# A change to a kernel

A Trainium2 kernel in raw Bass. Each change is traced through the code before it is run; then its result is given, and at the end why.

## The kernel

This version passes the check below. Parts that the changes do not touch are left out, as marked.

~~~python
from contextlib import ExitStack
import concourse.bass as bass
from concourse import mybir
from concourse.alu_op_type import AluOpType as ALU
F32 = mybir.dt.float32
I32 = mybir.dt.int32
BF16 = mybir.dt.bfloat16
ACT = mybir.ActivationFunctionType
AX_X = mybir.AxisListType.X
P = 128
BIG = 1.0e30
SLOPE = 0.2
EPS = 1e-5
ROUND = 12582912.0
class Signal:
    def __init__(self, sem):
        self.sem, self.value = sem, 0
    def after(self, instruction, n=1):
        instruction.then_inc(self.sem, n)
        self.value += n
        return self.sem, self.value
def wait(engine, *marks):
    for sem, value in marks:
        engine.wait_ge(sem, value)
def edge_network(nc, t, out):
    N, F = t["x"].shape
    L = t["src"].shape[1]
    NB = -(-N // P)
    NP = NB * P
    CHUNKS = L
    FULL, REST = N // P, N % P
    G = 16
    RING = 3
    W = F + 2
    groups = [(j, min(j + G, L)) for j in range(0, L, G)]
    vector, scalar, tensor, pool, sync = nc.vector, nc.scalar, nc.tensor, nc.gpsimd, nc.sync
    CB = -(-CHUNKS // P)
    BL = CB * P
    WINDOWS = NP + P
    P_compact = nc.dram_tensor("P_compact", (WINDOWS, F), F32).ap()
    rank_rows = nc.dram_tensor("rank_rows", (2, P * BL), BF16).ap()
    first_ranks = nc.dram_tensor("first_ranks", (1, P * CB), I32).ap()
    Q_table = nc.dram_tensor("Q_table", (NP, F), F32).ap()
    H_table = nc.dram_tensor("H_table", (NP, W), F32).ap()
    run_max = nc.dram_tensor("run_max", (P * L, F), F32).ap()
    WR = 2
    run_sum = nc.dram_tensor("run_sum", (P * L, W), F32).ap()
    carry_sum = nc.dram_tensor("carry_sum", (P, W), F32).ap()
    ad_edges = nc.dram_tensor("ad_edges", (P * L, 1), F32).ap()
    with ExitStack() as ctx:
        def sb(name, shape, dt=F32):
            return ctx.enter_context(nc.sbuf_tensor(name, shape, dt))
        def signal(name):
            return Signal(ctx.enter_context(nc.semaphore(name)))
        def nodes(flat, width):
            return flat[:, 0:NB * width].rearrange("p (k f) -> p k f", f=width)
        ident, tri, ones = sb("ident", [P, P]), sb("tri", [P, P]), sb("ones", [P, P])
        shift, wrap, iota_row = sb("shift", [P, P]), sb("wrap", [P, P]), sb("iota_row", [P, P])
        iota_i, iota_col_i = sb("iota_i", [P, P], I32), sb("iota_col_i", [P, 1], I32)
        next_i, next_n = sb("next_i", [P, NB], I32), sb("next_n", [P, NB])
        x_sb = sb("x_sb", [P, NB, F])
        turned = sb("turned", [P, NP])
        tab_flat = sb("tab_flat", [P, NB * W])
        tab = tab_flat[:, :].rearrange("p (k f) -> p k f", f=W)
        ring_a, ring_b = sb("ring_a", [P, NB * W]), sb("ring_b", [P, NB * W])
        src_i, dst_i = sb("src_i", [P, L], I32), sb("dst_i", [P, L], I32)
        srcT_i = src_i
        neg_wide, ad_wide = sb("neg_wide", [P, BL]), sb("ad_wide", [P, BL])
        neg, ad_exp = neg_wide[:, 0:L], ad_wide[:, 0:L]
        chunk_dst, rank = ad_wide[:, :].bitcast(I32), neg_wide
        fresh, pair = sb("fresh", [P, BL]), sb("pair", [P, 2, BL], BF16)
        before = sb("before", [P, 1], I32)
        first_rank, first_rank_i = sb("first_rank", [P, CB]), sb("first_rank_i", [P, CB], I32)
        total, iota_col = sb("total", [P, 2]), sb("iota_col", [P, 1])
        first_row = sb("first_row", [1, P * CB], I32)
        onto, scanned = sb("onto", [P, 2, 512]), sb("scanned", [P, 2, 512])
        weights = {n: sb(n, [P, w]) for n, w in (
            ("W1", F), ("W2a", F), ("W2b", F), ("Wpq", 2 * F), ("W3", F), ("Wt", F))}
        conv_w = [sb(f"conv_w{c}", [P, W]) for c in range(2)]
        b1_col = sb("b1_col", [P, 1])
        att_cols = [sb(f"att{c}", [P, 2]) for c in range(2)]
        bias = {n: sb(n + "_rows", [P, F]) for n in ("b2", "b3", "c1", "c2")}
        NC13 = -(-CHUNKS // P)
        cf_i, cf_part = sb("cf_i", [P, NC13], I32), sb("cf_part", [P, 2, NC13], I32)
        cf_f = sb("cf_f", [P, 2, NC13])
        onehot = sb("onehot", [P, 2, P])
        small = {n: sb(n, [P, NB]) for n in (
            "cnt", "base", "cfle", "row_f", "ends", "starts", "empty", "negE", "negC", "s0", "s1", "s2", "s3",
            "mean", "rstd", "ad", "rmax", "mfin")}
        row_i, end_i, pe_i, start_i, place_i = (sb(n, [P, NB], I32) for n in ("row_i", "end_i", "pe_i", "start_i", "place_i"))
        zero_tile = sb("zero_tile", [P, W])
        rows = {n: sb("r_" + n, [P, P]) for n in ("dfirst", "dlast", "link", "ra", "adl", "rs", "ma", "ms", "l", "cc")}
        state, state_shift = sb("state", [P, P]), sb("state_shift", [P, 3, P])
        carry_sb = sb("carry_sb", [P, W])
        dcol = sb("dcol", [P, 2])
# ... lines 96 to 100 left out
        ps = [ctx.enter_context(nc.psum_tensor(f"ps{i}", [P, 512], F32)) for i in range(8)]
        vec, act, pe, gp = signal("vec"), signal("act"), signal("pe"), signal("gp")
        loads = {n: signal("ld_" + n) for n in ("x", "w", "edges", "cf", "chunks", "firsts", "rows", "ad", "adx")}
        stores = {n: signal("st_" + n) for n in ("tabs", "compact0", "pscatter", "ranks", "h", "carry", "zero", "adscatter", "out", "run")}
# ... lines 105 to 108 left out
        zeroed = gp.after(pool.memset(x_sb[:, NB - 1, :], 0.0))
        wait(sync, zeroed)
        x_in = t["x"][0:FULL * P, :].rearrange("(k p) f -> p k f", p=P)
        loads["x"].after(sync.dma_start(x_sb[:, 0:FULL, :], x_in), 16)
        x_ready = loads["x"].after(sync.dma_start(x_sb[0:REST, FULL, :], t["x"][FULL * P:N, :]), 16)
        ld = loads["w"]
        W2 = t["W2"]
        for dst, srcap in (
            (weights["W1"][:, :], t["W1"]), (weights["W2a"][:, :], W2[0:F, :]), (weights["W2b"][:, :], W2[F:2 * F, :]),
            (weights["W3"][:, :], t["W3"]), (conv_w[0][:, 0:F], t["C1"]), (conv_w[1][:, 0:F], t["C2"]),
            (b1_col[:, :], t["b1"].rearrange("(p a) -> p a", a=1)),
            (att_cols[0][:, 0:1], t["as1"].rearrange("(p a) -> p a", a=1)),
            (att_cols[0][:, 1:2], t["ad1"].rearrange("(p a) -> p a", a=1)),
            (att_cols[1][:, 0:1], t["as2"].rearrange("(p a) -> p a", a=1)),
            (att_cols[1][:, 1:2], t["ad2"].rearrange("(p a) -> p a", a=1)),
        ) + tuple((bias[n][:, :], t[k].rearrange("(a f) -> a f", a=1).broadcast_to([P, F]))
                  for n, k in (("b2", "b2"), ("b3", "b3"), ("c1", "cb1"), ("c2", "cb2"))):
            w_ready = ld.after(scalar.dma_start(dst, srcap), 16)
        edges_ready = loads["edges"].after(sync.dma_start(dst_i[:, :], t["dst"]), 16)
        srcT_ready = loads["firsts"].after(sync.dma_start(srcT_i[:, :], t["srcT"]), 16)
        flat_dst = t["dst"].rearrange("p l -> (p l)").rearrange("(c e) -> c e", e=P)
        padded = gp.after(pool.memset(cf_i[:, :], NP + P))
        wait(sync, padded)
        with nc.allow_non_contiguous_dma(reason="one value of every 128, once"):
            for k in range(NC13):
                n = min(P, CHUNKS - k * P)
                cf_ready = loads["cf"].after(sync.dma_start(cf_i[0:n, k:k + 1], flat_dst[k * P:k * P + n, 0:1]), 16)
        m = gp.after(pool.memset(zero_tile[:, :], 0.0))
        wait(scalar, m)
        for k in range(0, WINDOWS, P):
            compact_zeroed = stores["compact0"].after(scalar.dma_start(P_compact[k:k + P, :], zero_tile[:, 0:F]), 16)
        blank = gp.after(pool.memset(chunk_dst, N))
        gp_before = gp.after(pool.memset(before[:, :], -1))
        wait(sync, blank, gp_before)
        flat = t["dst"].rearrange("p l -> (p l)")
        full, rest = P * L // BL, P * L % BL
        loads["chunks"].after(sync.dma_start(chunk_dst[0:full, :], flat[0:full * BL].rearrange("(p l) -> p l", l=BL)), 16)
        loads["chunks"].after(sync.dma_start(chunk_dst[full:full + 1, 0:rest], flat[full * BL:].rearrange("(a l) -> a l", a=1)), 16)
        with nc.allow_non_contiguous_dma(reason="one value for each partition, once"):
            chunks_ready = loads["chunks"].after(sync.dma_start(
                before[1:full + 1, :], flat[0:full * BL].rearrange("(p l) -> p l", l=BL)[:, BL - 1:BL]), 16)
        gp.after(pool.memset(ident[:, :], 0.0))
        gp.after(pool.memset(ones[:, :], 1.0))
        gp.after(pool.memset(tri[:, :], 1.0))
        gp.after(pool.memset(shift[:, :], 0.0))
        made = gp.after(pool.memset(wrap[:, :], 0.0))
        wait(pool, made)
        for m, op, fill, base, step, cm in ((ident, ALU.not_equal, 1.0, 0, -1, 1), (tri, ALU.is_ge, 0.0, 0, 1, -1),
                                            (shift, ALU.not_equal, 1.0, 1, -1, 1), (wrap, ALU.not_equal, 1.0, 1 - P, -1, 1)):
# ... lines 158 to 161 left out
        consts = gp.after(pool.iota(next_i[:, :], pattern=[[P, NB]], base=1, channel_multiplier=1))
        wait(vector, consts, w_ready, cf_ready, edges_ready)
# ... lines 164 to 166 left out
        vec.after(vector.tensor_tensor(weights["Wpq"][:, 0:F], weights["W2a"][:, :], weights["W2b"][:, :], ALU.subtract))
        folded = vec.after(vector.tensor_copy(weights["Wpq"][:, F:2 * F], weights["W2b"][:, :]))
# ... lines 169 to 173 left out
        for k in range(NC13):
            wait(vector, m, *([used] if used else []))
            vec.after(vector.tensor_scalar(onehot[:, 0, :], iota_row[:, :], cf_f[:, 0, k:k + 1], None, ALU.is_equal))
            hot = vec.after(vector.tensor_scalar(onehot[:, 1, 0:NB], iota_row[:, 0:NB], cf_f[:, 1, k:k + 1], None, ALU.is_equal))
            wait(tensor, hot)
            used = pe.after(tensor.matmul(ps[0][:, 0:NB], lhsT=onehot[:, 0, :], rhs=onehot[:, 1, 0:NB],
                                          start=(k == 0), stop=(k == NC13 - 1)))
        wait(vector, used)
        m = vec.after(vector.tensor_copy(small["cnt"][:, :], ps[0][:, 0:NB]))
        def count_up(o, values, ready):
            wait(tensor, ready)
            pe.after(tensor.matmul(ps[1][:, 0:NB], lhsT=tri[:, :], rhs=values, start=True, stop=True))
            m = pe.after(tensor.matmul(ps[2][:, 0:NB], lhsT=ones[:, :], rhs=values, start=True, stop=True))
            wait(vector, m)
            m = vec.after(vector.tensor_copy(small["s0"][:, :], ps[2][:, 0:NB]))
            wait(vector, m)
            m = vec.after(vector.tensor_tensor_scan(small["base"][:, :], ones[:, 0:NB], small["s0"][:, :], 0.0, ALU.mult, ALU.add))
            wait(vector, m)
            m = vec.after(vector.tensor_tensor(small["base"][:, :], small["base"][:, :], small["s0"][:, :], ALU.subtract))
            wait(vector, m)
            return vec.after(vector.tensor_tensor(o, ps[1][:, 0:NB], small["base"][:, :], ALU.add))
        m = count_up(small["cfle"][:, :], small["cnt"][:, :], m)
        wait(vector, m)
        m = vec.after(vector.tensor_scalar(small["row_f"][:, :], small["cfle"][:, :], -1.0, 0.0, ALU.add, ALU.max))
        wait(vector, m)
        m = vec.after(vector.tensor_copy(row_i[:, :], small["row_f"][:, :]))
        wait(pool, m)
        dst_rows = ring_a[:, :].bitcast(I32)[:, 0:NP].rearrange("p (k e) -> p k e", e=P)
        for k in range(NB):
            m = loads["rows"].after(pool.indirect_dma_start(
                out=dst_rows[:, k, :], out_offset=None, in_=flat_dst,
                in_offset=bass.IndirectOffsetOnAxis(ap=row_i[:, k:k + 1], axis=0)), 16)
        wait(vector, chunks_ready)
        vec.after(vector.tensor_tensor(fresh[:, 1:BL], chunk_dst[:, 1:BL], chunk_dst[:, 0:BL - 1], ALU.not_equal))
        m2 = vec.after(vector.tensor_tensor(fresh[:, 0:1], chunk_dst[:, 0:1], before[:, :], ALU.not_equal))
        wait(vector, m2)
        vec.after(vector.tensor_scalar(pair[:, 1, :], fresh[:, :], -BIG, None, ALU.mult))
        m2 = vec.after(vector.tensor_tensor_scan(rank[:, :], ones[:, 0:1].to_broadcast([P, BL]), fresh[:, :], 0.0, ALU.mult, ALU.add))
        wait(vector, m2)
        m2 = vec.after(vector.tensor_copy(total[:, 0:1], rank[:, BL - 1:BL]))
        wait(tensor, m2)
        m2 = pe.after(tensor.matmul(ps[3][:, 0:1], lhsT=tri[:, :], rhs=total[:, 0:1], start=True, stop=True))
        wait(vector, m2)
        m2 = vec.after(vector.tensor_tensor(total[:, 1:2], ps[3][:, 0:1], total[:, 0:1], ALU.subtract))
        wait(vector, m2)
        firsts = rank[:, :].rearrange("p (c e) -> p c e", e=P)[:, :, 0]
        m2 = vec.after(vector.tensor_copy(first_rank[:, :], firsts))
# ... lines 221 to 223 left out
        m2 = vec.after(vector.tensor_scalar(first_rank_i[:, :], first_rank[:, :], total[:, 1:2], -1.0, ALU.add, ALU.add))
        wait(sync, m2)
        stores["ranks"].after(sync.dma_start(rank_rows.rearrange("s (p l) -> p s l", p=P), pair[:, :, :]), 16)
        ranks_stored = stores["ranks"].after(sync.dma_start(first_ranks.rearrange("a (p c) -> p (a c)", p=P), first_rank_i[:, :]), 16)
        wait(sync, ranks_stored)
        firsts_ready = loads["firsts"].after(sync.dma_start(first_row[:, :], first_ranks), 16)
        wait(vector, m)
        below = ring_a[:, 0:NP].rearrange("p (k e) -> p k e", e=P)
        m = vec.after(vector.tensor_tensor(below, dst_rows, next_n[:, :].unsqueeze(2).to_broadcast([P, NB, P]), ALU.is_lt))
        wait(vector, m)
        m = vec.after(vector.tensor_reduce(small["s0"][:, :], below, AX_X, ALU.add))
        wait(vector, m)
        m = ends_ready = vec.after(vector.scalar_tensor_tensor(out=small["ends"][:, :], in0=small["row_f"][:, :], scalar=float(P),
                                                  in1=small["s0"][:, :], op0=ALU.mult, op1=ALU.add))
        rows_free = m
        wait(tensor, m)
        tensor.matmul(ps[1][:, 0:NB], lhsT=shift[:, :], rhs=small["ends"][:, :], start=True, stop=False)
        m = pe.after(tensor.matmul(ps[1][:, 1:NB], lhsT=wrap[:, :], rhs=small["ends"][:, 0:NB - 1], start=False, stop=True))
# ... lines 242 to 244 left out
        s = small
        def chain(instructions):
            mark = None
            for make in instructions:
                mark = vec.after(make())
                wait(vector, mark)
            return mark
        index_ready = chain([
            lambda: vector.tensor_tensor(s["empty"][:, :], s["ends"][:, :], s["starts"][:, :], ALU.is_equal),
            lambda: vector.tensor_scalar(s["negE"][:, :], s["empty"][:, :], -BIG, None, ALU.mult),
            lambda: vector.scalar_tensor_tensor(out=s["s0"][:, :], in0=s["empty"][:, :], scalar=1.0e6, in1=s["starts"][:, :],
                                                op0=ALU.mult, op1=ALU.add),
            lambda: vector.tensor_copy(start_i[:, :], s["s0"][:, :]),
            lambda: vector.tensor_scalar(s["s0"][:, :], s["ends"][:, :], -1.0, 0.0, ALU.add, ALU.max),
            lambda: vector.tensor_copy(end_i[:, :], s["s0"][:, :]),
            lambda: vector.tensor_scalar(s["s1"][:, :], s["s0"][:, :], 0.5, 1.0 / L, ALU.add, ALU.mult),
            lambda: vector.tensor_scalar(s["s1"][:, :], s["s1"][:, :], -0.5, ROUND, ALU.add, ALU.add),
            lambda: vector.tensor_scalar(s["s1"][:, :], s["s1"][:, :], -ROUND, None, ALU.add),
            lambda: vector.tensor_copy(pe_i[:, :], s["s1"][:, :]),
            lambda: vector.scalar_tensor_tensor(out=s["s0"][:, :], in0=s["s1"][:, :], scalar=float(L), in1=s["starts"][:, :],
                                                op0=ALU.mult, op1=ALU.is_le),
# ... lines 266 to 282 left out
        dcol_ready = vec.after(vector.tensor_copy(dcol[:, 1:2], dst_i[:, L - 1:L]))
        def spread(column, bank):
            return pe.after(tensor.matmul(bank, lhsT=column.to_broadcast([P, P]), rhs=ident[:, :], start=True, stop=True))
        wait(tensor, dcol_ready, rank_index)
        spread(dcol[:, 0:1], ps[0][:, 0:P])
        m = spread(dcol[:, 1:2], ps[1][:, 0:P])
# ... lines 289 to 299 left out
        def turn(source, ready):
            wait(tensor, ready)
            free = {}
            for q, k0 in enumerate(range(0, NB, 4)):
                bank, ks = ps[6 + q % 2], range(k0, min(k0 + 4, NB))
                if q % 2 in free:
                    wait(tensor, free[q % 2])
                for k in ks:
                    mark = pe.after(tensor.transpose(bank[:, (k - k0) * P:(k - k0 + 1) * P], source[:, k, 0:F], ident[:, :]))
                wait(scalar, mark)
                n = len(ks) * P
                free[q % 2] = act.after(scalar.activation(turned[:, k0 * P:k0 * P + n], bank[:, 0:n], ACT.Copy))
            return free[q % 2]
        turned_x = turn(x_sb, x_ready)
        wait(tensor, w_ready, turned_x)
        free = {}
        for q, c0 in enumerate(range(0, NP, 512)):
            n = min(512, NP - c0)
            b = 2 + q % 2
            if b in free:
                wait(tensor, free[b])
            mark = pe.after(tensor.matmul(ps[b][:, 0:n], lhsT=weights["W1"][:, :], rhs=turned[:, c0:c0 + n], start=True, stop=True))
            wait(scalar, mark)
            free[b] = act.after(scalar.activation(turned[:, c0:c0 + n], ps[b][:, 0:n], ACT.Identity, bias=b1_col[:, 0:1]))
        h_ready = free[b]
        wait(tensor, h_ready, folded)
        p_stage, q_stage = nodes(tab_flat, F), nodes(ring_b, F)
        free = {}
        for q, k0 in enumerate(range(0, NB, 2)):
            ks = range(k0, min(k0 + 2, NB))
            b = 4 + q % 2
            if b in free:
                wait(tensor, free[b])
            for i, k in enumerate(ks):
                mark = pe.after(tensor.matmul(ps[b][:, i * 256:(i + 1) * 256], lhsT=turned[:, k * P:(k + 1) * P],
                                              rhs=weights["Wpq"][:, :], start=True, stop=True))
            wait(vector, mark)
            n = len(ks)
            both = ps[b][:, 0:n * 256].rearrange("p (k s f) -> p k s f", s=2, f=F)
            vec.after(vector.tensor_tensor(p_stage[:, k0:k0 + n, :], both[:, :, 0, :],
                                           bias["b2"][:, :].unsqueeze(1).to_broadcast([P, n, F]), ALU.add))
            free[b] = vec.after(vector.tensor_copy(q_stage[:, k0:k0 + n, :], both[:, :, 1, :]))
        pq_ready = free[b]
        wait(sync, pq_ready)
        tables_stored = stores["tabs"].after(sync.dma_start(Q_table.rearrange("(k p) f -> p k f", p=P), q_stage), 16)
        wait(pool, pq_ready, rank_index, compact_zeroed)
# ... lines 346 to 352 left out
        o_ring = ring_b[:, 0:RING * G * F].rearrange("p (s g f) -> p s g f", s=RING, f=F)
        wait(pool, tables_stored)
        wait(sync, p_scattered, firsts_ready, pq_ready)
        wait(scalar, tables_stored)
        quads = [(g, a, min(4, j1 - j0 - a)) for g, (j0, j1) in enumerate(groups) for a in range(0, j1 - j0, 4)]
        last_of = {g: i for i, (g, a, n) in enumerate(quads)}
        placed, relued, multiplied, scan_done, turned_back, evacuated, stored = {}, {}, {}, {}, {}, {}, {}
        gathered, windowed = {}, {}
        def gather_q(g):
            j0, j1 = groups[g]
            slot = g % RING
            if g >= RING:
                wait(pool, placed[last_of[g - RING]])
            for j in range(j0, j1):
                gathered[g] = q_sem[slot].after(pool.indirect_dma_start(
                    out=q_ring[:, slot, j - j0, :], out_offset=None, in_=Q_table,
                    in_offset=bass.IndirectOffsetOnAxis(ap=srcT_i[:, j:j + 1], axis=0)), 16)
        def load_windows(g):
            j0, j1 = groups[g]
            slot = g % WR
            if g >= WR:
                wait(sync, placed[last_of[g - WR]], scan_done[last_of[g - WR]])
            b = b_sem[slot].after(sync.dma_start(
                b_ring[:, slot, :, 0:(j1 - j0) * P],
                rank_rows[:, j0 * P:j1 * P].unsqueeze(0).to_broadcast([P, 2, (j1 - j0) * P])), 16)
            for j in range(j0, j1, 4):
                n = min(4, j1 - j)
                _, at = nc.values_load_multi_w_load_instructions(first_row[0:1, j:j + n], engines=[sync.engine],
                                                                 min_val=0, max_val=WINDOWS - P)
                for i in range(n):
                    w = w_sem[slot].after(sync.dma_start(w_ring[:, slot, j + i - j0, :], P_compact[bass.ds(at[i], P), :]), 16)
            windowed[g] = (w, b)
        def stage_a(i):
            g, a, n = quads[i]
            b = i % 2
            if i >= 2:
                wait(vector, placed[i - 2])
            wait(vector, windowed[g][1])
            hot = vec.after(vector.tensor_scalar(onto[:, b, 0:n * P], b_ring[:, g % WR, 0, a * P:(a + n) * P],
                                                 iota_col[:, 0:1], None, ALU.is_equal))
            if i >= 2:
                wait(tensor, relued[i - 2])
            wait(tensor, gathered[g], windowed[g][0], hot)
            for c in range(n):
                piece = ps[b][:, c * P:(c + 1) * P]
                pe.after(tensor.matmul(piece, lhsT=q_ring[:, g % RING, a + c, :], rhs=ident[:, :], start=True, stop=False))
                placed[i] = pe.after(tensor.matmul(piece, lhsT=w_ring[:, g % WR, a + c, :], rhs=onto[:, b, c * P:(c + 1) * P],
                                                   start=False, stop=True))
            if i >= 2:
                wait(scalar, multiplied[i - 2])
            wait(scalar, placed[i])
            relued[i] = act.after(scalar.activation(m1T[:, b, 0:n * P], ps[b][:, 0:n * P], ACT.Relu))
        def stage_b(i):
            g, a, n = quads[i]
            b = i % 2
            if i >= 2:
                wait(tensor, scan_done[i - 2])
            wait(tensor, relued[i])
            multiplied[i] = pe.after(tensor.matmul(ps[2 + b][:, 0:n * P], lhsT=weights["W3"][:, :], rhs=m1T[:, b, 0:n * P],
                                                   start=True, stop=True))
            if i >= 2:
                wait(vector, turned_back[i - 2])
            if i >= 1:
                wait(vector, scan_done[i - 1])
            wait(vector, multiplied[i])
            initial = scanned[:, 1 - b, quads[i - 1][2] * P - 1:quads[i - 1][2] * P] if i else 0.0
            scan_done[i] = vec.after(vector.tensor_tensor_scan(
                scanned[:, b, 0:n * P], b_ring[:, g % WR, 1, a * P:(a + n) * P], ps[2 + b][:, 0:n * P], initial, ALU.add, ALU.max))
        def stage_c(i):
            g, a, n = quads[i]
            b, slot = i % 2, g % RING
            if i >= 2:
                wait(tensor, evacuated[i - 2])
            wait(tensor, scan_done[i])
            for c in range(n):
                turned_back[i] = pe.after(tensor.transpose(ps[4 + b][:, c * P:(c + 1) * P], scanned[:, b, c * P:(c + 1) * P], ident[:, :]))
            if a == 0 and g >= RING:
                wait(scalar, stored[g - RING])
            wait(scalar, turned_back[i])
            evacuated[i] = act.after(scalar.activation(o_ring[:, slot, a:a + n, :],
                                                       ps[4 + b][:, 0:n * P].rearrange("p (c f) -> p c f", f=F), ACT.Copy))
            if i == last_of[g]:
                j0, j1 = groups[g]
                wait(sync, evacuated[i])
                stored[g] = s_sem[slot].after(sync.dma_start(
                    run_max.rearrange("(c p) f -> p c f", p=P)[:, j0:j1, :], o_ring[:, slot, 0:j1 - j0, :]), 16)
        wait(pool, srcT_ready)
        load_windows(0)
        for i in range(len(quads) + 2):
# ... lines 442 to 446 left out
            if 0 <= i - 1 < len(quads):
                stage_b(i - 1)
            if i < len(quads) and a == 0 and g + 1 < len(groups):
                load_windows(g + 1)
            if i >= 2:
                stage_c(i - 2)
        last_quad = len(quads) - 1
        def gather_nodes(table, index, view, mark_sig):
            for k in range(NB):
                mark = mark_sig.after(pool.indirect_dma_start(
                    out=view[:, k, :], out_offset=None, in_=table,
                    in_offset=bass.IndirectOffsetOnAxis(ap=index[:, k:k + 1], axis=0)), 16)
            return mark
        def over(small_ap, width):
            return small_ap.unsqueeze(2).to_broadcast([P, NB, width])
        E = nodes(ring_a, F)
        wait(pool, *list(stored.values())[-RING:], placed[last_quad])
        m = gather_nodes(run_max, end_i, E, loads["rows"])
        wait(vector, m)
# ... lines 466 to 470 left out
        ])
        def layernorm(y, squares):
            chain([
                lambda: vector.tensor_reduce(s["mean"][:, :], y, AX_X, ALU.add),
# ... lines 475 to 487 left out
        x1_ready = layernorm(x_sb[:, :, :], nodes(ring_a, F))
        wait(sync, x1_ready, gathered[len(groups) - 1])
        src_ready = loads["x"].after(sync.dma_start(src_i[:, :], t["src"]), 16)
        wait(pool, src_ready)
# ... lines 492 to 496 left out
        for layer in range(2):
            w = conv_w[layer]
            wait(tensor, ready)
            m = pe.after(tensor.transpose(ps[6][:, 0:P], w[:, 0:F], ident[:, :]))
            wait(vector, m)
# ... lines 502 to 534 left out
            with nc.allow_non_contiguous_dma(reason="one column, once a layer"):
                wait(sync, tab_ready)
                adn = nc.dram_tensor(f"ad_nodes{layer}", (NP, 1), F32).ap()
# ... lines 538 to 656 left out
            E, C = nodes(ring_a, W), nodes(ring_b, W)
# ... lines 658 to 661 left out
            def leaky_sum(o, a, b):
                return [lambda: vector.tensor_tensor(o, a, b, ALU.add),
                        lambda: vector.scalar_tensor_tensor(out=o, in0=o, scalar=SLOPE, in1=o, op0=ALU.mult, op1=ALU.max)]
# ... lines 665 to 702 left out
_NAMES = {"x": "x", "srcT": "src", "src": "src", "dst": "dst", "W1": "L0_gnn_W1", "b1": "L0_gnn_b1", "W2": "L0_gnn_W2",
# ... lines 704 to 706 left out
def kernel(**inputs):
# ... lines 708 to 710 left out
    N, F = inputs["x"].shape
    E = inputs["src"].shape[0]
    L = -(-E // 128)
    nc = bacc.Bacc("TRN2", target_bir_lowering=False, num_devices=1)
    arrays, aps = {}, {}
    for short, name in _NAMES.items():
# ... lines 717 to 722 left out
        aps[short] = nc.dram_tensor(f"in_{short}", a.shape, mybir.dt.from_np(a.dtype), kind="ExternalInput").ap()
    out = nc.dram_tensor("out", (N, F), F32, kind="ExternalOutput").ap()
# ... lines 725 to 728 left out
~~~

## The check

Each version is built for the chip and then run in the instruction-level simulator with its race detector on. The run must end, and the outputs must be finite and agree with the reference within bounds. A version can fail by a data race, a semaphore race, a deadlock, NaN or inf, wrong values, a read of memory that it has not written, or a refusal by the build. The simulator fills memory that was never written with NaN and refuses most reads of bytes that still belong to an earlier tile.

## Change 1, to the kernel above

~~~diff
--- before.py
+++ after.py
@@ -43,7 +43,7 @@
     Q_table = nc.dram_tensor("Q_table", (NP, F), F32).ap()
     H_table = nc.dram_tensor("H_table", (NP, W), F32).ap()
     run_max = nc.dram_tensor("run_max", (P * L, F), F32).ap()
-    WR = 2
+    WR = 3
     run_sum = nc.dram_tensor("run_sum", (P * L, W), F32).ap()
     carry_sum = nc.dram_tensor("carry_sum", (P, W), F32).ap()
     ad_edges = nc.dram_tensor("ad_edges", (P * L, 1), F32).ap()
@@ -68,12 +68,13 @@
         neg_wide, ad_wide = sb("neg_wide", [P, BL]), sb("ad_wide", [P, BL])
         neg, ad_exp = neg_wide[:, 0:L], ad_wide[:, 0:L]
         chunk_dst, rank = ad_wide[:, :].bitcast(I32), neg_wide
-        fresh, pair = sb("fresh", [P, BL]), sb("pair", [P, 2, BL], BF16)
+        pair = sb("pair", [P, 2, BL], BF16)
+        fresh = ring_b[:, 0:BL]
         before = sb("before", [P, 1], I32)
         first_rank, first_rank_i = sb("first_rank", [P, CB]), sb("first_rank_i", [P, CB], I32)
         total, iota_col = sb("total", [P, 2]), sb("iota_col", [P, 1])
         first_row = sb("first_row", [1, P * CB], I32)
-        onto, scanned = sb("onto", [P, 2, 512]), sb("scanned", [P, 2, 512])
+        onto, scanned = sb("onto", [P, 3, 512]), sb("scanned", [P, 2, 512])
         weights = {n: sb(n, [P, w]) for n, w in (
             ("W1", F), ("W2a", F), ("W2b", F), ("Wpq", 2 * F), ("W3", F), ("Wt", F))}
         conv_w = [sb(f"conv_w{c}", [P, W]) for c in range(2)]
@@ -100,58 +101,22 @@
         ad_first = sb("ad_first", [P, 1])
         ps = [ctx.enter_context(nc.psum_tensor(f"ps{i}", [P, 512], F32)) for i in range(8)]
         vec, act, pe, gp = signal("vec"), signal("act"), signal("pe"), signal("gp")
-        loads = {n: signal("ld_" + n) for n in ("x", "w", "edges", "cf", "chunks", "firsts", "rows", "ad", "adx")}
+        loads = {n: signal("ld_" + n) for n in ("x", "w", "edges", "cf", "chunks", "firsts", "srcT", "fix", "rows", "ad", "adx")}
         stores = {n: signal("st_" + n) for n in ("tabs", "compact0", "pscatter", "ranks", "h", "carry", "zero", "adscatter", "out", "run")}
         q_sem = [signal(f"q_slot{i}") for i in range(RING)]
         w_sem = [signal(f"w_slot{i}") for i in range(WR)]
         b_sem = [signal(f"b_slot{i}") for i in range(WR)]
         s_sem = [signal(f"s_slot{i}") for i in range(RING)]
-        zeroed = gp.after(pool.memset(x_sb[:, NB - 1, :], 0.0))
-        wait(sync, zeroed)
-        x_in = t["x"][0:FULL * P, :].rearrange("(k p) f -> p k f", p=P)
-        loads["x"].after(sync.dma_start(x_sb[:, 0:FULL, :], x_in), 16)
-        x_ready = loads["x"].after(sync.dma_start(x_sb[0:REST, FULL, :], t["x"][FULL * P:N, :]), 16)
-        ld = loads["w"]
-        W2 = t["W2"]
-        for dst, srcap in (
-            (weights["W1"][:, :], t["W1"]), (weights["W2a"][:, :], W2[0:F, :]), (weights["W2b"][:, :], W2[F:2 * F, :]),
-            (weights["W3"][:, :], t["W3"]), (conv_w[0][:, 0:F], t["C1"]), (conv_w[1][:, 0:F], t["C2"]),
-            (b1_col[:, :], t["b1"].rearrange("(p a) -> p a", a=1)),
-            (att_cols[0][:, 0:1], t["as1"].rearrange("(p a) -> p a", a=1)),
-            (att_cols[0][:, 1:2], t["ad1"].rearrange("(p a) -> p a", a=1)),
-            (att_cols[1][:, 0:1], t["as2"].rearrange("(p a) -> p a", a=1)),
-            (att_cols[1][:, 1:2], t["ad2"].rearrange("(p a) -> p a", a=1)),
-        ) + tuple((bias[n][:, :], t[k].rearrange("(a f) -> a f", a=1).broadcast_to([P, F]))
-                  for n, k in (("b2", "b2"), ("b3", "b3"), ("c1", "cb1"), ("c2", "cb2"))):
-            w_ready = ld.after(scalar.dma_start(dst, srcap), 16)
-        edges_ready = loads["edges"].after(sync.dma_start(dst_i[:, :], t["dst"]), 16)
-        srcT_ready = loads["firsts"].after(sync.dma_start(srcT_i[:, :], t["srcT"]), 16)
-        flat_dst = t["dst"].rearrange("p l -> (p l)").rearrange("(c e) -> c e", e=P)
+        flat = t["dst"].rearrange("p l -> (p l)")
+        flat_dst = flat.rearrange("(c e) -> c e", e=P)
         padded = gp.after(pool.memset(cf_i[:, :], NP + P))
         wait(sync, padded)
         with nc.allow_non_contiguous_dma(reason="one value of every 128, once"):
-            for k in range(NC13):
-                n = min(P, CHUNKS - k * P)
-                cf_ready = loads["cf"].after(sync.dma_start(cf_i[0:n, k:k + 1], flat_dst[k * P:k * P + n, 0:1]), 16)
-        m = gp.after(pool.memset(zero_tile[:, :], 0.0))
-        wait(scalar, m)
-        for k in range(0, WINDOWS, P):
-            compact_zeroed = stores["compact0"].after(scalar.dma_start(P_compact[k:k + P, :], zero_tile[:, 0:F]), 16)
-        blank = gp.after(pool.memset(chunk_dst, N))
-        gp_before = gp.after(pool.memset(before[:, :], -1))
-        wait(sync, blank, gp_before)
-        flat = t["dst"].rearrange("p l -> (p l)")
-        full, rest = P * L // BL, P * L % BL
-        loads["chunks"].after(sync.dma_start(chunk_dst[0:full, :], flat[0:full * BL].rearrange("(p l) -> p l", l=BL)), 16)
-        loads["chunks"].after(sync.dma_start(chunk_dst[full:full + 1, 0:rest], flat[full * BL:].rearrange("(a l) -> a l", a=1)), 16)
-        with nc.allow_non_contiguous_dma(reason="one value for each partition, once"):
-            chunks_ready = loads["chunks"].after(sync.dma_start(
-                before[1:full + 1, :], flat[0:full * BL].rearrange("(p l) -> p l", l=BL)[:, BL - 1:BL]), 16)
-        gp.after(pool.memset(ident[:, :], 0.0))
-        gp.after(pool.memset(ones[:, :], 1.0))
-        gp.after(pool.memset(tri[:, :], 1.0))
-        gp.after(pool.memset(shift[:, :], 0.0))
-        made = gp.after(pool.memset(wrap[:, :], 0.0))
+            whole = CHUNKS // P
+            loads["cf"].after(sync.dma_start(cf_i[:, 0:whole], flat_dst[0:whole * P, 0:1].rearrange("(k p) a -> p (k a)", p=P)), 16)
+            cf_ready = loads["cf"].after(sync.dma_start(cf_i[0:CHUNKS - whole * P, whole:whole + 1], flat_dst[whole * P:CHUNKS, 0:1]), 16)
+        for m, value in ((ident, 0.0), (ones, 1.0), (tri, 1.0), (shift, 0.0), (wrap, 0.0), (zero_tile, 0.0)):
+            made = gp.after(pool.memset(m[:, :], value))
         wait(pool, made)
         for m, op, fill, base, step, cm in ((ident, ALU.not_equal, 1.0, 0, -1, 1), (tri, ALU.is_ge, 0.0, 0, 1, -1),
                                             (shift, ALU.not_equal, 1.0, 1, -1, 1), (wrap, ALU.not_equal, 1.0, 1 - P, -1, 1)):
@@ -160,12 +125,42 @@
         gp.after(pool.iota(iota_i[:, :], pattern=[[1, P]], base=0, channel_multiplier=0))
         gp.after(pool.iota(iota_col_i[:, :], pattern=[[0, 1]], base=0, channel_multiplier=1))
         consts = gp.after(pool.iota(next_i[:, :], pattern=[[P, NB]], base=1, channel_multiplier=1))
-        wait(vector, consts, w_ready, cf_ready, edges_ready)
+        gp.after(pool.memset(x_sb[:, NB - 1, :], 0.0))
+        gp.after(pool.memset(chunk_dst, N))
+        blank = gp.after(pool.memset(before[:, :], -1))
+        wait(sync, blank)
+        x_in = t["x"][0:FULL * P, :].rearrange("(k p) f -> p k f", p=P)
+        loads["x"].after(sync.dma_start(x_sb[:, 0:FULL, :], x_in), 16)
+        x_ready = loads["x"].after(sync.dma_start(x_sb[0:REST, FULL, :], t["x"][FULL * P:N, :]), 16)
+        full, rest = P * L // BL, P * L % BL
+        loads["chunks"].after(sync.dma_start(chunk_dst[0:full, :], flat[0:full * BL].rearrange("(p l) -> p l", l=BL)), 16)
+        loads["chunks"].after(sync.dma_start(chunk_dst[full:full + 1, 0:rest], flat[full * BL:].rearrange("(a l) -> a l", a=1)), 16)
+        with nc.allow_non_contiguous_dma(reason="one value for each partition, once"):
+            chunks_ready = loads["chunks"].after(sync.dma_start(
+                before[1:full + 1, :], flat[0:full * BL].rearrange("(p l) -> p l", l=BL)[:, BL - 1:BL]), 16)
+        srcT_ready = loads["srcT"].after(sync.dma_start(srcT_i[:, :], t["srcT"]), 16)
+        edges_ready = loads["edges"].after(sync.dma_start(dst_i[:, :], t["dst"]), 16)
+        ld = loads["w"]
+        W2 = t["W2"]
+        def column(name):
+            return t[name].rearrange("(p a) -> p a", a=1)
+        for dst, srcap in (
+            (weights["W1"][:, :], t["W1"]), (b1_col[:, :], column("b1")),
+            (weights["W2a"][:, :], W2[0:F, :]), (weights["W2b"][:, :], W2[F:2 * F, :]),
+            (bias["b2"][:, :], t["b2"].rearrange("(a f) -> a f", a=1).broadcast_to([P, F])),
+            (weights["W3"][:, :], t["W3"]), (conv_w[0][:, 0:F], t["C1"]), (conv_w[1][:, 0:F], t["C2"]),
+            (att_cols[0][:, 0:1], column("as1")), (att_cols[0][:, 1:2], column("ad1")),
+            (att_cols[1][:, 0:1], column("as2")), (att_cols[1][:, 1:2], column("ad2")),
+        ) + tuple((bias[n][:, :], t[k].rearrange("(a f) -> a f", a=1).broadcast_to([P, F]))
+                  for n, k in (("b3", "b3"), ("c1", "cb1"), ("c2", "cb2"))):
+            w_ready = ld.after(scalar.dma_start(dst, srcap), 16)
+        wait(scalar, made)
+        compact_zeroed = stores["compact0"].after(scalar.dma_start(
+            P_compact.rearrange("(k p) f -> p k f", p=P), zero_tile[:, 0:F].unsqueeze(1).to_broadcast([P, WINDOWS // P, F])), 16)
+        wait(vector, consts, cf_ready)
         vec.after(vector.tensor_copy(iota_row[:, :], iota_i[:, :]))
         vec.after(vector.tensor_copy(next_n[:, :], next_i[:, :]))
         vec.after(vector.tensor_copy(iota_col[:, :], iota_col_i[:, :]))
-        vec.after(vector.tensor_tensor(weights["Wpq"][:, 0:F], weights["W2a"][:, :], weights["W2b"][:, :], ALU.subtract))
-        folded = vec.after(vector.tensor_copy(weights["Wpq"][:, F:2 * F], weights["W2b"][:, :]))
         vec.after(vector.tensor_scalar(cf_part[:, 0, :], cf_i[:, :], P - 1, None, ALU.bitwise_and))
         m = vec.after(vector.tensor_scalar(cf_part[:, 1, :], cf_i[:, :], 7, None, ALU.logical_shift_right))
         wait(vector, m)
@@ -200,7 +195,7 @@
         wait(pool, m)
         dst_rows = ring_a[:, :].bitcast(I32)[:, 0:NP].rearrange("p (k e) -> p k e", e=P)
         for k in range(NB):
-            m = loads["rows"].after(pool.indirect_dma_start(
+            rows_gathered = loads["rows"].after(pool.indirect_dma_start(
                 out=dst_rows[:, k, :], out_offset=None, in_=flat_dst,
                 in_offset=bass.IndirectOffsetOnAxis(ap=row_i[:, k:k + 1], axis=0)), 16)
         wait(vector, chunks_ready)
@@ -227,76 +222,6 @@
         ranks_stored = stores["ranks"].after(sync.dma_start(first_ranks.rearrange("a (p c) -> p (a c)", p=P), first_rank_i[:, :]), 16)
         wait(sync, ranks_stored)
         firsts_ready = loads["firsts"].after(sync.dma_start(first_row[:, :], first_ranks), 16)
-        wait(vector, m)
-        below = ring_a[:, 0:NP].rearrange("p (k e) -> p k e", e=P)
-        m = vec.after(vector.tensor_tensor(below, dst_rows, next_n[:, :].unsqueeze(2).to_broadcast([P, NB, P]), ALU.is_lt))
-        wait(vector, m)
-        m = vec.after(vector.tensor_reduce(small["s0"][:, :], below, AX_X, ALU.add))
-        wait(vector, m)
-        m = ends_ready = vec.after(vector.scalar_tensor_tensor(out=small["ends"][:, :], in0=small["row_f"][:, :], scalar=float(P),
-                                                  in1=small["s0"][:, :], op0=ALU.mult, op1=ALU.add))
-        rows_free = m
-        wait(tensor, m)
-        tensor.matmul(ps[1][:, 0:NB], lhsT=shift[:, :], rhs=small["ends"][:, :], start=True, stop=False)
-        m = pe.after(tensor.matmul(ps[1][:, 1:NB], lhsT=wrap[:, :], rhs=small["ends"][:, 0:NB - 1], start=False, stop=True))
-        wait(vector, m)
-        m = vec.after(vector.tensor_copy(small["starts"][:, :], ps[1][:, 0:NB]))
-        wait(vector, m)
-        s = small
-        def chain(instructions):
-            mark = None
-            for make in instructions:
-                mark = vec.after(make())
-                wait(vector, mark)
-            return mark
-        index_ready = chain([
-            lambda: vector.tensor_tensor(s["empty"][:, :], s["ends"][:, :], s["starts"][:, :], ALU.is_equal),
-            lambda: vector.tensor_scalar(s["negE"][:, :], s["empty"][:, :], -BIG, None, ALU.mult),
-            lambda: vector.scalar_tensor_tensor(out=s["s0"][:, :], in0=s["empty"][:, :], scalar=1.0e6, in1=s["starts"][:, :],
-                                                op0=ALU.mult, op1=ALU.add),
-            lambda: vector.tensor_copy(start_i[:, :], s["s0"][:, :]),
-            lambda: vector.tensor_scalar(s["s0"][:, :], s["ends"][:, :], -1.0, 0.0, ALU.add, ALU.max),
-            lambda: vector.tensor_copy(end_i[:, :], s["s0"][:, :]),
-            lambda: vector.tensor_scalar(s["s1"][:, :], s["s0"][:, :], 0.5, 1.0 / L, ALU.add, ALU.mult),
-            lambda: vector.tensor_scalar(s["s1"][:, :], s["s1"][:, :], -0.5, ROUND, ALU.add, ALU.add),
-            lambda: vector.tensor_scalar(s["s1"][:, :], s["s1"][:, :], -ROUND, None, ALU.add),
-            lambda: vector.tensor_copy(pe_i[:, :], s["s1"][:, :]),
-            lambda: vector.scalar_tensor_tensor(out=s["s0"][:, :], in0=s["s1"][:, :], scalar=float(L), in1=s["starts"][:, :],
-                                                op0=ALU.mult, op1=ALU.is_le),
-            lambda: vector.tensor_scalar(s["negC"][:, :], s["s0"][:, :], -BIG, None, ALU.mult),
-            lambda: vector.tensor_scalar(s["cnt"][:, :], s["empty"][:, :], -1.0, 1.0, ALU.mult, ALU.add),
-        ])
-        m = count_up(s["s3"][:, :], s["cnt"][:, :], index_ready)
-        wait(vector, m)
-        rank_index = chain([
-            lambda: vector.scalar_tensor_tensor(out=s["s3"][:, :], in0=s["empty"][:, :], scalar=1.0e6, in1=s["s3"][:, :],
-                                                op0=ALU.mult, op1=ALU.add),
-            lambda: vector.tensor_scalar(s["s3"][:, :], s["s3"][:, :], -1.0, None, ALU.add),
-            lambda: vector.tensor_copy(place_i[:, :], s["s3"][:, :]),
-        ])
-        wait(vector, ranks_stored)
-        m2 = vec.after(vector.tensor_tensor(neg[:, 1:L], dst_i[:, 1:L], dst_i[:, 0:L - 1], ALU.not_equal))
-        vec.after(vector.memset(neg[:, 0:1], -BIG))
-        wait(vector, m2)
-        neg_ready = vec.after(vector.tensor_scalar(neg[:, 1:L], neg[:, 1:L], -BIG, None, ALU.mult))
-        vec.after(vector.tensor_copy(dcol[:, 0:1], dst_i[:, 0:1]))
-        dcol_ready = vec.after(vector.tensor_copy(dcol[:, 1:2], dst_i[:, L - 1:L]))
-        def spread(column, bank):
-            return pe.after(tensor.matmul(bank, lhsT=column.to_broadcast([P, P]), rhs=ident[:, :], start=True, stop=True))
-        wait(tensor, dcol_ready, rank_index)
-        spread(dcol[:, 0:1], ps[0][:, 0:P])
-        m = spread(dcol[:, 1:2], ps[1][:, 0:P])
-        wait(vector, m)
-        r = rows
-        vec.after(vector.tensor_copy(r["dfirst"][:, :], ps[0][:, 0:P]))
-        chain([
-            lambda: vector.tensor_copy(r["dlast"][:, :], ps[1][:, 0:P]),
-            lambda: vector.memset(r["link"][:, :], 0.0),
-            lambda: vector.tensor_tensor(r["link"][:, 1:P], r["dfirst"][:, 1:P], r["dlast"][:, 0:P - 1], ALU.is_equal),
-            lambda: vector.tensor_tensor(r["cc"][:, :], r["dfirst"][:, :], r["dlast"][:, :], ALU.is_equal),
-            lambda: vector.tensor_tensor(r["link"][:, :], r["link"][:, :], r["cc"][:, :], ALU.mult),
-        ])
-        link_ready = chain([lambda: vector.tensor_scalar(r["link"][:, :], r["link"][:, :], -1.0, BIG, ALU.add, ALU.mult)])
         def turn(source, ready):
             wait(tensor, ready)
             free = {}
@@ -310,6 +235,9 @@
                 n = len(ks) * P
                 free[q % 2] = act.after(scalar.activation(turned[:, k0 * P:k0 * P + n], bank[:, 0:n], ACT.Copy))
             return free[q % 2]
+        wait(vector, w_ready)
+        vec.after(vector.tensor_tensor(weights["Wpq"][:, 0:F], weights["W2a"][:, :], weights["W2b"][:, :], ALU.subtract))
+        folded = vec.after(vector.tensor_copy(weights["Wpq"][:, F:2 * F], weights["W2b"][:, :]))
         turned_x = turn(x_sb, x_ready)
         wait(tensor, w_ready, turned_x)
         free = {}
@@ -336,13 +264,84 @@
             wait(vector, mark)
             n = len(ks)
             both = ps[b][:, 0:n * 256].rearrange("p (k s f) -> p k s f", s=2, f=F)
-            vec.after(vector.tensor_tensor(p_stage[:, k0:k0 + n, :], both[:, :, 0, :],
-                                           bias["b2"][:, :].unsqueeze(1).to_broadcast([P, n, F]), ALU.add))
-            free[b] = vec.after(vector.tensor_copy(q_stage[:, k0:k0 + n, :], both[:, :, 1, :]))
-        pq_ready = free[b]
+            p_free = vec.after(vector.tensor_tensor(p_stage[:, k0:k0 + n, :], both[:, :, 0, :],
+                                                    bias["b2"][:, :].unsqueeze(1).to_broadcast([P, n, F]), ALU.add))
+            wait(scalar, p_free)
+            free[b] = act.after(scalar.activation(q_stage[:, k0:k0 + n, :], both[:, :, 1, :], ACT.Copy))
+        pq_ready, p_ready = free[b], p_free
         wait(sync, pq_ready)
         tables_stored = stores["tabs"].after(sync.dma_start(Q_table.rearrange("(k p) f -> p k f", p=P), q_stage), 16)
-        wait(pool, pq_ready, rank_index, compact_zeroed)
+        wait(vector, rows_gathered)
+        below = ring_a[:, 0:NP].rearrange("p (k e) -> p k e", e=P)
+        m = vec.after(vector.tensor_tensor(below, dst_rows, next_n[:, :].unsqueeze(2).to_broadcast([P, NB, P]), ALU.is_lt))
+        wait(vector, m)
+        m = vec.after(vector.tensor_reduce(small["s0"][:, :], below, AX_X, ALU.add))
+        wait(vector, m)
+        m = ends_ready = vec.after(vector.scalar_tensor_tensor(out=small["ends"][:, :], in0=small["row_f"][:, :], scalar=float(P),
+                                                  in1=small["s0"][:, :], op0=ALU.mult, op1=ALU.add))
+        rows_free = m
+        wait(tensor, m)
+        tensor.matmul(ps[1][:, 0:NB], lhsT=shift[:, :], rhs=small["ends"][:, :], start=True, stop=False)
+        m = pe.after(tensor.matmul(ps[1][:, 1:NB], lhsT=wrap[:, :], rhs=small["ends"][:, 0:NB - 1], start=False, stop=True))
+        wait(vector, m)
+        m = vec.after(vector.tensor_copy(small["starts"][:, :], ps[1][:, 0:NB]))
+        wait(vector, m)
+        s = small
+        def chain(instructions):
+            mark = None
+            for make in instructions:
+                mark = vec.after(make())
+                wait(vector, mark)
+            return mark
+        index_ready = chain([
+            lambda: vector.tensor_tensor(s["empty"][:, :], s["ends"][:, :], s["starts"][:, :], ALU.is_equal),
+            lambda: vector.tensor_scalar(s["negE"][:, :], s["empty"][:, :], -BIG, None, ALU.mult),
+            lambda: vector.scalar_tensor_tensor(out=s["s0"][:, :], in0=s["empty"][:, :], scalar=1.0e6, in1=s["starts"][:, :],
+                                                op0=ALU.mult, op1=ALU.add),
+            lambda: vector.tensor_copy(start_i[:, :], s["s0"][:, :]),
+            lambda: vector.tensor_scalar(s["s0"][:, :], s["ends"][:, :], -1.0, 0.0, ALU.add, ALU.max),
+            lambda: vector.tensor_copy(end_i[:, :], s["s0"][:, :]),
+            lambda: vector.tensor_scalar(s["s1"][:, :], s["s0"][:, :], 0.5, 1.0 / L, ALU.add, ALU.mult),
+            lambda: vector.tensor_scalar(s["s1"][:, :], s["s1"][:, :], -0.5, ROUND, ALU.add, ALU.add),
+            lambda: vector.tensor_scalar(s["s1"][:, :], s["s1"][:, :], -ROUND, None, ALU.add),
+            lambda: vector.tensor_copy(pe_i[:, :], s["s1"][:, :]),
+            lambda: vector.scalar_tensor_tensor(out=s["s0"][:, :], in0=s["s1"][:, :], scalar=float(L), in1=s["starts"][:, :],
+                                                op0=ALU.mult, op1=ALU.is_le),
+            lambda: vector.tensor_scalar(s["negC"][:, :], s["s0"][:, :], -BIG, None, ALU.mult),
+            lambda: vector.tensor_scalar(s["cnt"][:, :], s["empty"][:, :], -1.0, 1.0, ALU.mult, ALU.add),
+        ])
+        m = count_up(s["s3"][:, :], s["cnt"][:, :], index_ready)
+        wait(vector, m)
+        rank_index = chain([
+            lambda: vector.scalar_tensor_tensor(out=s["s3"][:, :], in0=s["empty"][:, :], scalar=1.0e6, in1=s["s3"][:, :],
+                                                op0=ALU.mult, op1=ALU.add),
+            lambda: vector.tensor_scalar(s["s3"][:, :], s["s3"][:, :], -1.0, None, ALU.add),
+            lambda: vector.tensor_copy(place_i[:, :], s["s3"][:, :]),
+        ])
+        wait(vector, ranks_stored)
+        m2 = vec.after(vector.tensor_tensor(neg[:, 1:L], dst_i[:, 1:L], dst_i[:, 0:L - 1], ALU.not_equal))
+        vec.after(vector.memset(neg[:, 0:1], -BIG))
+        wait(vector, m2)
+        neg_ready = vec.after(vector.tensor_scalar(neg[:, 1:L], neg[:, 1:L], -BIG, None, ALU.mult))
+        vec.after(vector.tensor_copy(dcol[:, 0:1], dst_i[:, 0:1]))
+        dcol_ready = vec.after(vector.tensor_copy(dcol[:, 1:2], dst_i[:, L - 1:L]))
+        def spread(column, bank):
+            return pe.after(tensor.matmul(bank, lhsT=column.to_broadcast([P, P]), rhs=ident[:, :], start=True, stop=True))
+        wait(tensor, dcol_ready, rank_index)
+        spread(dcol[:, 0:1], ps[0][:, 0:P])
+        m = spread(dcol[:, 1:2], ps[1][:, 0:P])
+        wait(vector, m)
+        r = rows
+        vec.after(vector.tensor_copy(r["dfirst"][:, :], ps[0][:, 0:P]))
+        chain([
+            lambda: vector.tensor_copy(r["dlast"][:, :], ps[1][:, 0:P]),
+            lambda: vector.memset(r["link"][:, :], 0.0),
+            lambda: vector.tensor_tensor(r["link"][:, 1:P], r["dfirst"][:, 1:P], r["dlast"][:, 0:P - 1], ALU.is_equal),
+            lambda: vector.tensor_tensor(r["cc"][:, :], r["dfirst"][:, :], r["dlast"][:, :], ALU.is_equal),
+            lambda: vector.tensor_tensor(r["link"][:, :], r["link"][:, :], r["cc"][:, :], ALU.mult),
+        ])
+        link_ready = chain([lambda: vector.tensor_scalar(r["link"][:, :], r["link"][:, :], -1.0, BIG, ALU.add, ALU.mult)])
+        wait(pool, p_ready, rank_index, compact_zeroed)
         for k in range(NB):
             p_scattered = stores["pscatter"].after(pool.indirect_dma_start(
                 out=P_compact, out_offset=bass.IndirectOffsetOnAxis(ap=place_i[:, k:k + 1], axis=0),
@@ -357,7 +356,7 @@
         quads = [(g, a, min(4, j1 - j0 - a)) for g, (j0, j1) in enumerate(groups) for a in range(0, j1 - j0, 4)]
         last_of = {g: i for i, (g, a, n) in enumerate(quads)}
         placed, relued, multiplied, scan_done, turned_back, evacuated, stored = {}, {}, {}, {}, {}, {}, {}
-        gathered, windowed = {}, {}
+        gathered, windowed, hot = {}, {}, {}
         def gather_q(g):
             j0, j1 = groups[g]
             slot = g % RING
@@ -382,21 +381,23 @@
                 for i in range(n):
                     w = w_sem[slot].after(sync.dma_start(w_ring[:, slot, j + i - j0, :], P_compact[bass.ds(at[i], P), :]), 16)
             windowed[g] = (w, b)
+        def spread_ranks(i):
+            g, a, n = quads[i]
+            if i >= 3:
+                wait(vector, placed[i - 3])
+            wait(vector, windowed[g][1])
+            hot[i] = vec.after(vector.tensor_scalar(onto[:, i % 3, 0:n * P], b_ring[:, g % WR, 0, a * P:(a + n) * P],
+                                                    iota_col[:, 0:1], None, ALU.is_equal))
         def stage_a(i):
             g, a, n = quads[i]
             b = i % 2
             if i >= 2:
-                wait(vector, placed[i - 2])
-            wait(vector, windowed[g][1])
-            hot = vec.after(vector.tensor_scalar(onto[:, b, 0:n * P], b_ring[:, g % WR, 0, a * P:(a + n) * P],
-                                                 iota_col[:, 0:1], None, ALU.is_equal))
-            if i >= 2:
                 wait(tensor, relued[i - 2])
-            wait(tensor, gathered[g], windowed[g][0], hot)
+            wait(tensor, gathered[g], windowed[g][0], hot[i])
             for c in range(n):
                 piece = ps[b][:, c * P:(c + 1) * P]
                 pe.after(tensor.matmul(piece, lhsT=q_ring[:, g % RING, a + c, :], rhs=ident[:, :], start=True, stop=False))
-                placed[i] = pe.after(tensor.matmul(piece, lhsT=w_ring[:, g % WR, a + c, :], rhs=onto[:, b, c * P:(c + 1) * P],
+                placed[i] = pe.after(tensor.matmul(piece, lhsT=w_ring[:, g % WR, a + c, :], rhs=onto[:, i % 3, c * P:(c + 1) * P],
                                                    start=False, stop=True))
             if i >= 2:
                 wait(scalar, multiplied[i - 2])
@@ -438,16 +439,20 @@
                     run_max.rearrange("(c p) f -> p c f", p=P)[:, j0:j1, :], o_ring[:, slot, 0:j1 - j0, :]), 16)
         wait(pool, srcT_ready)
         load_windows(0)
+        load_windows(1)
+        spread_ranks(0)
         for i in range(len(quads) + 2):
             if i < len(quads):
                 g, a, n = quads[i]
                 if a == 0:
                     gather_q(g)
                 stage_a(i)
+            if i + 1 < len(quads):
+                spread_ranks(i + 1)
             if 0 <= i - 1 < len(quads):
                 stage_b(i - 1)
-            if i < len(quads) and a == 0 and g + 1 < len(groups):
-                load_windows(g + 1)
+            if i < len(quads) and a == 0 and g + 2 < len(groups):
+                load_windows(g + 2)
             if i >= 2:
                 stage_c(i - 2)
         last_quad = len(quads) - 1
~~~

### Trace

1. Hunks in order.
   - `WR` goes 2 to 3: window slots and the semaphores `w_sem`, `b_sem`.
   - `fresh` becomes `ring_b[:, 0:BL]`; `onto` grows to three slots.
   - Signals `srcT` and `fix` are added.
   - Loads are reordered. `cf_i` arrives in two DMAs, `P_compact` is zeroed by one broadcast DMA, and constants are set earlier.
   - The Vector wait loses `w_ready` and `edges_ready`; `w_ready` returns before the `Wpq` fold.
   - `m` becomes `rows_gathered`.
   - The block from `below` to `link_ready` moves behind the W1 and Wpq loops.
   - `q_stage` is written by Scalar.
   - `spread_ranks` is split out of `stage_a`, and windows are loaded two groups ahead.

2. Do the two `cf` DMAs cover the same cells? The first fills columns 0 to `whole`-1, with source rows k*128+p at (p, k). The second fills the remaining rows of column `whole`. The pad memset precedes both through `wait(sync, padded)`. `cf_ready` is value 32, the full total of both, so no partial count can pass. A nonzero remainder is assumed by the printed slice; L is not printed.

3. Constants: `made` is the last of six memsets, including `zero_tile`. Pool waits on `made` before the selects, and Scalar waits on `made` before the broadcast store. `P_compact` has NP+128 rows, so k takes NB+1 values, and the source is [P, NB+1, F]. Pool waits on `compact_zeroed` before scattering. `blank` is the last of the memsets on `x_sb`, `chunk_dst` and `before`, and Sync waits for it before loading over them. This closes.

4. Is `fresh` in `ring_b` overwritten too early? Vector writes it and reads it in the `pair` and scan instructions. The next writer is Scalar's `activation(q_stage...)`, preceded by `wait(scalar, p_free)`. `p_free` is a later count on the same `vec` signal, and reaching it needs every earlier Vector increment. The reads are finished. `ring_b` holds NB*W elements and must already hold `o_ring`'s 3*16*F, which bounds it from below. Later `o_ring` writes stand behind `wait(scalar, tables_stored)`, which follows the read of `q_stage`.

5. The removed `edges_ready` wait. Formerly Vector waited on it before any use. Now `edges_ready = loads["edges"].after(sync.dma_start(dst_i[:, :], t["dst"]), 16)` is assigned, and no printed line waits on it. The first Vector read is `tensor_tensor(neg[:, 1:L], dst_i[:, 1:L], dst_i[:, 0:L - 1], ALU.not_equal)`. Its nearest waits are `ranks_stored` (`st_ranks`) and earlier Vector marks. Does `ranks_stored` carry the edges load? Sync issues the rank stores after the edges load, but Sync itself never waits on `ld_edges`. The Trainium skill's DMA page says completion is not FIFO per issuing engine and names the completion semaphore as the ordering an author has. The same page says a semaphore write lands after every earlier write from its SDMA engine, so on silicon a 16-engine rank store may trail the edges data. No wait in the printed code names `ld_edges`, however. This is an access whose own semaphore nobody consumes.

6. The moved block also carried Tensor waits. Formerly `wait(tensor, m)` on `ends` stood before the W1 loop, so Tensor knew Vector was past the rank work. Now the Tensor queue after the rank matmul reads as follows.
   - `matmul(ps[3][:, 0:1], lhsT=tri, rhs=total[:, 0:1])`, after a wait for the `total` copy.
   - `turn(x_sb, x_ready)`: waits on `ld_x`, then on `act` marks for banks 6 and 7.
   - `wait(tensor, w_ready, turned_x)`: a DMA signal and an `act` mark.
   - W1 loop: q=0 writes ps[2], q=1 writes ps[3][:, 0:512].

7. Who last read those banks? ps[2] was read by `count_up`'s copy into `s0`. Tensor's wait for the `total` copy is a later `vec` count, so that read is done. ps[3][:, 0:1] is read by Vector in `tensor_tensor(total[:, 1:2], ps[3][:, 0:1], total[:, 0:1], ALU.subtract)`, which comes after the rank matmul and after the `vec` count Tensor last saw.

8. Is that read ordered with the q=1 write to ps[3] by another road? In the W1 loop `if b in free` is false at q=0 and q=1, so no wait is placed there. q=1 needs only what Tensor already has: `x_ready` (Sync, after `blank`), `w_ready` (Scalar DMAs, no Vector wait before them) and `turned_x` (Scalar, which waited only on `pe`). Scalar's printed waits up to there are `made` and the `pe` marks, and neither comes from Vector. The first later Tensor wait on a late `vec` value is `wait(tensor, h_ready, folded)`, after the whole W1 loop. So the Vector read and Tensor write of bank ps[3], same columns and partitions, have no path between them. Lines 221 to 223 are left out; they sit inside the Vector sequence, and nothing printed indicates that they hold a Tensor wait.

9. The Trainium skill's PSUM page says a TensorE write and a VectorE read of one bank and quadrant at once is a collision, and that the hardware does not arbitrate. In typical timing the small read finishes long before the transposes are done, so values would probably come out right. A race detector that looks for ordering still has an unordered pair.

10. Remaining places. Wpq loop: `free[b]` is now the Scalar copy, which waited on `p_free`, so Tensor's reuse of banks 4 and 5 covers both readers, and the two readers are ordered. `p_ready` covers every `p_stage` write before Pool's scatter. ps[0] and ps[1] for `spread` and `stage_a` follow Vector reads through `rank_index` and `hot[0]`.

11. Stage loop. `onto` slot i%3: `spread_ranks(3)` at trip 2 waits `placed[0]`, the slot's previous reader. `load_windows(3)` is issued at the first quad of group 1 (i=4) and waits `placed[3]` and `scan_done[3]`; stage_b(3) ran just before it, so both keys exist. The `b_ring` row-0 read by `hot[3]` is covered because `placed[3]` waited on it. Sync waiting there blocks only later stores; `scan_done[3]` needs `turned_back[1]`, already traced. At the last quad the `i + 1` guard holds. No cycle appears. The sizes of `w_ring` and `b_ring` are in left-out lines, so no total can be formed.

12. Weighing: the WAR on bank ps[3] between Vector's `total` subtract and the second W1 matmul has no ordering in the printed code. The `dst_i` read has lost its only explicit wait, though DMA write ordering may mask it. Both are the same class, and neither points to wrong numbers first. The forecast is a data race.

Verdict before the run: it fails with a data race (chance of passing: 9 in 100).

### Result

The version failed with a data race.

~~~text
PsumBankConflict: PSUM bank conflict (core 0): PE WRITE(ps3) and the earlier DVE READ(ps3) both use PSUM bank 3, partitions 0-31, and nothing orders them: the earlier instruction is DVE instruction #45 and engine PE is only synchronized with DVE instructions through #44.
Prior Instruction I-363 : DVE TensorTensor wait:S[pe]>=16 out=[dt.float32@total_set+1:[[2, 128], [1, 1]]] in=[dt.float32@ps3_set:[[512, 128], [1, 1]], dt.float32@total_set:[[2, 128], [1, 1]]] op=AluOpType.subtract  update:S[vec]++1
Current Instruction I-469 :  PE Matmult out=[dt.float32@ps3_set:[[512, 128], [1, 512]]] in=[dt.float32@turned_set+512:[[6272, 128], [1, 512]], dt.float32@W1_set:[[128, 128], [1, 128]]] start_tensor_calc=True stop_tensor_calc=True tile_size=(128, 128) tile_position=(0, 0)  update:S[pe]++1
~~~

## Trying a fix

Step 8 found it: DVE #45 (I-363) is the `total` subtract, and #44 is the `total` copy that PE knows; I-469 is the second W1 matmul. Tensor needs a later `vec` mark, which `m2` holds. Step 5's unwaited `edges_ready` is restored too.

~~~diff
--- before.py
+++ after.py
@@ -240,5 +240,5 @@
         folded = vec.after(vector.tensor_copy(weights["Wpq"][:, F:2 * F], weights["W2b"][:, :]))
         turned_x = turn(x_sb, x_ready)
-        wait(tensor, w_ready, turned_x)
+        wait(tensor, w_ready, turned_x, m2)
         free = {}
         for q, c0 in enumerate(range(0, NP, 512)):
@@ -319,5 +319,5 @@
             lambda: vector.tensor_copy(place_i[:, :], s["s3"][:, :]),
         ])
-        wait(vector, ranks_stored)
+        wait(vector, ranks_stored, edges_ready)
         m2 = vec.after(vector.tensor_tensor(neg[:, 1:L], dst_i[:, 1:L], dst_i[:, 0:L - 1], ALU.not_equal))
         vec.after(vector.memset(neg[:, 0:1], -BIG))
~~~

At the W1 loop `m2` names the `first_rank_i` mark, a later `vec` count than the subtract, so ps[3] is free before the write. Vector reaches it without any later Tensor work, so no cycle arises. `edges_ready` covers both `dst_i` columns and `neg`. No space is added. The remaining risk is a second fault in the reordered block or the deeper window ring, whose declarations are left out. Chance of passing: 82 in 100.

The patched version passed the check.

The run confirms that the two waits together pass the check; neither was tested alone, and the patched version was not run on a chip. `m2` cures the ps[3] fault and keeps every part of the change. It orders somewhat more than the fault needs: the first W1 matmul, into ps[2], now also waits for the `first_rank_i` mark. That `edges_ready` was needed for the pass is not shown. The statement that Vector reaches the `m2` mark without later Tensor work rests also on lines 221 to 223, which are left out; the run bears out that no deadlock arises.

## Why change 1 failed

The deciding rule is that two engines on one PSUM bank and quadrant must be ordered, reads against writes included. It is in the message and in the Trainium skill's PSUM page. Before the change, `wait(tensor, m)` on `ends` stood ahead of the W1 loop, a later `vec` count than the subtract.

By that page an actual overlap on a chip raises `PSUM_COLLISION` and can spoil the read. No run shows whether the two would overlap in time, so step 9's remark on typical timing stays untested.

The trace in hindsight. Steps 6 to 8 decided it, and they hold: they list Tensor's waits after the rank matmul and find none on Vector before the W1 write to ps[3]. Step 11 says that the Sync wait in `load_windows` blocks only later stores; it also holds back the window loads that Sync issues behind it, which does not change the step's finding.

The second doubt, step 5's `dst_i` read without a wait on `edges_ready`, was not what the message named. The patched version restores that wait. Step 8 leaned on the left-out lines 221 to 223 holding no Tensor wait on the subtract, which the message bears out. Step 2 assumed a nonzero remainder, and step 11 could not total the ring sizes; the patched version built and ran with both.

To carry over. When a block is moved behind another loop, list the waits that go with it and check, for each PSUM bank that loop uses, whether its first access is still ordered, by its own wait or through another engine, after the last access of any other engine to the same bank and quadrant.
